# ScalarE row sums: destination of the elementwise output and the semaphore that counts the sums

A Trainium2 kernel in raw Bass, reviewed for correctness before it was run.

## The reference

~~~python
import numpy as np
import jax
import jax.numpy as jnp
def _softmax(x, axis=-1):
    return jax.nn.softmax(x, axis=axis)
def _gelu(x):
    return jax.nn.gelu(x, approximate=True)
def _silu(x):
    return jax.nn.silu(x)
def _sigmoid(x):
    return jax.nn.sigmoid(x)
def _layernorm(x, axis=-1, eps=1e-05):
    m = jnp.mean(x, axis=axis, keepdims=True)
    v = jnp.var(x, axis=axis, keepdims=True)
    return (x - m) / jnp.sqrt(v + eps)
def _scatter_add(tgt, idx, src, axis=0):
    return tgt.at[idx].add(src)
def _segment_sum(src, seg, n):
    return jax.ops.segment_sum(src, seg, n)
kernel_name = 'mk_dlrm_tower_d1_rec_r8_7e560a'
def setup_inputs(seed: int=0):
    np.random.seed(seed)
    _w = jnp.asarray
    def _rec_inputs():
        import jax
        import jax.numpy as jnp
        _tk = jax.random.key(seed)
        dense_ctx = jax.random.normal(jax.random.fold_in(_tk, 190), (512, 16), jnp.float32)
        ids = jnp.stack([jax.random.randint(jax.random.fold_in(_tk, 200 + f), (512,), 0, v, jnp.int32) for f, v in enumerate([1250, 12500, 125000, 12500, 1000, 1250, 1000, 1000, 1250, 12500, 12500, 1250, 12500, 125000, 1000, 125000, 1000, 12500, 1000, 12500, 1000, 12500, 1250, 1250, 1000, 1250, 1000, 1250, 1000, 1250, 1000, 1000])], axis=1)
        tbl_0 = 0.05 * jax.random.normal(jax.random.fold_in(_tk, 500 + 0), (1250, 64), jnp.float32)
        tbl_1 = 0.05 * jax.random.normal(jax.random.fold_in(_tk, 500 + 1), (12500, 64), jnp.float32)
        tbl_2 = 0.05 * jax.random.normal(jax.random.fold_in(_tk, 500 + 2), (125000, 64), jnp.float32)
        tbl_3 = 0.05 * jax.random.normal(jax.random.fold_in(_tk, 500 + 3), (12500, 64), jnp.float32)
        tbl_4 = 0.05 * jax.random.normal(jax.random.fold_in(_tk, 500 + 4), (1000, 64), jnp.float32)
        tbl_5 = 0.05 * jax.random.normal(jax.random.fold_in(_tk, 500 + 5), (1250, 64), jnp.float32)
        tbl_6 = 0.05 * jax.random.normal(jax.random.fold_in(_tk, 500 + 6), (1000, 64), jnp.float32)
        tbl_7 = 0.05 * jax.random.normal(jax.random.fold_in(_tk, 500 + 7), (1000, 64), jnp.float32)
        tbl_8 = 0.05 * jax.random.normal(jax.random.fold_in(_tk, 500 + 8), (1250, 64), jnp.float32)
        tbl_9 = 0.05 * jax.random.normal(jax.random.fold_in(_tk, 500 + 9), (12500, 64), jnp.float32)
        tbl_10 = 0.05 * jax.random.normal(jax.random.fold_in(_tk, 500 + 10), (12500, 64), jnp.float32)
        tbl_11 = 0.05 * jax.random.normal(jax.random.fold_in(_tk, 500 + 11), (1250, 64), jnp.float32)
        tbl_12 = 0.05 * jax.random.normal(jax.random.fold_in(_tk, 500 + 12), (12500, 64), jnp.float32)
        tbl_13 = 0.05 * jax.random.normal(jax.random.fold_in(_tk, 500 + 13), (125000, 64), jnp.float32)
        tbl_14 = 0.05 * jax.random.normal(jax.random.fold_in(_tk, 500 + 14), (1000, 64), jnp.float32)
        tbl_15 = 0.05 * jax.random.normal(jax.random.fold_in(_tk, 500 + 15), (125000, 64), jnp.float32)
        tbl_16 = 0.05 * jax.random.normal(jax.random.fold_in(_tk, 500 + 16), (1000, 64), jnp.float32)
        tbl_17 = 0.05 * jax.random.normal(jax.random.fold_in(_tk, 500 + 17), (12500, 64), jnp.float32)
        tbl_18 = 0.05 * jax.random.normal(jax.random.fold_in(_tk, 500 + 18), (1000, 64), jnp.float32)
        tbl_19 = 0.05 * jax.random.normal(jax.random.fold_in(_tk, 500 + 19), (12500, 64), jnp.float32)
        tbl_20 = 0.05 * jax.random.normal(jax.random.fold_in(_tk, 500 + 20), (1000, 64), jnp.float32)
        tbl_21 = 0.05 * jax.random.normal(jax.random.fold_in(_tk, 500 + 21), (12500, 64), jnp.float32)
        tbl_22 = 0.05 * jax.random.normal(jax.random.fold_in(_tk, 500 + 22), (1250, 64), jnp.float32)
        tbl_23 = 0.05 * jax.random.normal(jax.random.fold_in(_tk, 500 + 23), (1250, 64), jnp.float32)
        tbl_24 = 0.05 * jax.random.normal(jax.random.fold_in(_tk, 500 + 24), (1000, 64), jnp.float32)
        tbl_25 = 0.05 * jax.random.normal(jax.random.fold_in(_tk, 500 + 25), (1250, 64), jnp.float32)
        tbl_26 = 0.05 * jax.random.normal(jax.random.fold_in(_tk, 500 + 26), (1000, 64), jnp.float32)
        tbl_27 = 0.05 * jax.random.normal(jax.random.fold_in(_tk, 500 + 27), (1250, 64), jnp.float32)
        tbl_28 = 0.05 * jax.random.normal(jax.random.fold_in(_tk, 500 + 28), (1000, 64), jnp.float32)
        tbl_29 = 0.05 * jax.random.normal(jax.random.fold_in(_tk, 500 + 29), (1250, 64), jnp.float32)
        tbl_30 = 0.05 * jax.random.normal(jax.random.fold_in(_tk, 500 + 30), (1000, 64), jnp.float32)
        tbl_31 = 0.05 * jax.random.normal(jax.random.fold_in(_tk, 500 + 31), (1000, 64), jnp.float32)
        _rk = jax.random.fold_in(_tk, 7)
        W_top1 = 0.0441942 * jax.random.normal(jax.random.fold_in(_tk, 801), (512, 512), jnp.float32)
        W_top2 = 0.0441942 * jax.random.normal(jax.random.fold_in(_tk, 802), (512, 256), jnp.float32)
        W_top3 = 0.0625 * jax.random.normal(jax.random.fold_in(_tk, 803), (256, 1), jnp.float32)
        b_top1 = jnp.zeros((512,), jnp.float32)
        b_top2 = jnp.zeros((256,), jnp.float32)
        return (dense_ctx, ids, tbl_0, tbl_1, tbl_2, tbl_3, tbl_4, tbl_5, tbl_6, tbl_7, tbl_8, tbl_9, tbl_10, tbl_11, tbl_12, tbl_13, tbl_14, tbl_15, tbl_16, tbl_17, tbl_18, tbl_19, tbl_20, tbl_21, tbl_22, tbl_23, tbl_24, tbl_25, tbl_26, tbl_27, tbl_28, tbl_29, tbl_30, tbl_31, W_top1, b_top1, W_top2, b_top2, W_top3)
    dense_ctx, ids, tbl_0, tbl_1, tbl_2, tbl_3, tbl_4, tbl_5, tbl_6, tbl_7, tbl_8, tbl_9, tbl_10, tbl_11, tbl_12, tbl_13, tbl_14, tbl_15, tbl_16, tbl_17, tbl_18, tbl_19, tbl_20, tbl_21, tbl_22, tbl_23, tbl_24, tbl_25, tbl_26, tbl_27, tbl_28, tbl_29, tbl_30, tbl_31, W_top1, b_top1, W_top2, b_top2, W_top3 = _rec_inputs()
    def _L0_rec_setup():
        import jax, jax.numpy as jnp
        import numpy as np
        key = jax.random.key(seed)
        k1, k2 = jax.random.split(key)
        B, F, D = (512, 32, 64)
        P = F * (F - 1) // 2
        x = jax.random.normal(k1, (B, F, D), dtype=jnp.float32)
        W = jax.random.normal(k2, (P, D, D), dtype=jnp.float32) * (1.0 / np.sqrt(D))
        return {'x': x, 'W': W}
    _L0_rec_all = _L0_rec_setup()
    _L0_rec_in = {k: v for k, v in _L0_rec_all.items() if k in ('W',)}
    del _L0_rec_all
    return {'dense_ctx': dense_ctx, 'ids': ids, 'tbl_0': tbl_0, 'tbl_1': tbl_1, 'tbl_2': tbl_2, 'tbl_3': tbl_3, 'tbl_4': tbl_4, 'tbl_5': tbl_5, 'tbl_6': tbl_6, 'tbl_7': tbl_7, 'tbl_8': tbl_8, 'tbl_9': tbl_9, 'tbl_10': tbl_10, 'tbl_11': tbl_11, 'tbl_12': tbl_12, 'tbl_13': tbl_13, 'tbl_14': tbl_14, 'tbl_15': tbl_15, 'tbl_16': tbl_16, 'tbl_17': tbl_17, 'tbl_18': tbl_18, 'tbl_19': tbl_19, 'tbl_20': tbl_20, 'tbl_21': tbl_21, 'tbl_22': tbl_22, 'tbl_23': tbl_23, 'tbl_24': tbl_24, 'tbl_25': tbl_25, 'tbl_26': tbl_26, 'tbl_27': tbl_27, 'tbl_28': tbl_28, 'tbl_29': tbl_29, 'tbl_30': tbl_30, 'tbl_31': tbl_31, 'W_top1': W_top1, 'b_top1': b_top1, 'W_top2': W_top2, 'b_top2': b_top2, 'W_top3': W_top3, 'L0_rec_W': _L0_rec_in['W']}
def reference(dense_ctx, ids, tbl_0, tbl_1, tbl_2, tbl_3, tbl_4, tbl_5, tbl_6, tbl_7, tbl_8, tbl_9, tbl_10, tbl_11, tbl_12, tbl_13, tbl_14, tbl_15, tbl_16, tbl_17, tbl_18, tbl_19, tbl_20, tbl_21, tbl_22, tbl_23, tbl_24, tbl_25, tbl_26, tbl_27, tbl_28, tbl_29, tbl_30, tbl_31, W_top1, b_top1, W_top2, b_top2, W_top3, L0_rec_W):
    import jax
    import jax.numpy as jnp
    def _L0_rec_ref(x, W):
        import jax, jax.numpy as jnp
        import numpy as np
        F = x.shape[1]
        idx_i, idx_j = np.triu_indices(F, k=1)
        xi = x[:, idx_i, :]
        xj = x[:, idx_j, :]
        left = jnp.einsum('bpd,pde->bpe', xi, W)
        out = jnp.sum(left * xj, axis=-1)
        return out
    e = jnp.stack([tbl_0[ids[:, 0]], tbl_1[ids[:, 1]], tbl_2[ids[:, 2]], tbl_3[ids[:, 3]], tbl_4[ids[:, 4]], tbl_5[ids[:, 5]], tbl_6[ids[:, 6]], tbl_7[ids[:, 7]], tbl_8[ids[:, 8]], tbl_9[ids[:, 9]], tbl_10[ids[:, 10]], tbl_11[ids[:, 11]], tbl_12[ids[:, 12]], tbl_13[ids[:, 13]], tbl_14[ids[:, 14]], tbl_15[ids[:, 15]], tbl_16[ids[:, 16]], tbl_17[ids[:, 17]], tbl_18[ids[:, 18]], tbl_19[ids[:, 19]], tbl_20[ids[:, 20]], tbl_21[ids[:, 21]], tbl_22[ids[:, 22]], tbl_23[ids[:, 23]], tbl_24[ids[:, 24]], tbl_25[ids[:, 25]], tbl_26[ids[:, 26]], tbl_27[ids[:, 27]], tbl_28[ids[:, 28]], tbl_29[ids[:, 29]], tbl_30[ids[:, 30]], tbl_31[ids[:, 31]]], axis=1)
    z = _L0_rec_ref(e, L0_rec_W)
    z = z.reshape(z.shape[0], -1)
    h = jnp.concatenate([z, dense_ctx], axis=1)
    h = jnp.maximum(h @ W_top1 + b_top1, 0.0)
    h = jnp.maximum(h @ W_top2 + b_top2, 0.0)
    y = h @ W_top3
    return y
_drawn_inputs = setup_inputs
def setup_inputs(seed=0):
    import zlib
    import numpy as np
    out = dict(_drawn_inputs(seed))
    spreads = {'b_top1': (0.0, 0.1), 'b_top2': (0.0, 0.1)}
    factors = {}
    for name, (base, spread) in spreads.items():
        noise = np.random.default_rng([zlib.crc32(name.encode()), seed]).standard_normal(out[name].shape)
        drawn = base * np.exp(spread * noise) if base else spread * noise
        out[name] = jnp.asarray(drawn.astype(out[name].dtype))
    for name, factor in factors.items():
        out[name] = (out[name] * factor).astype(out[name].dtype)
    return out
~~~

## The kernel before

This version passed the check below.

~~~python
from contextlib import ExitStack
import numpy as np
import concourse.bass as bass
from concourse import mybir
ALU = mybir.AluOpType
ACT = mybir.ActivationFunctionType
AXIS = mybir.AxisListType
F32 = mybir.dt.float32
I32 = mybir.dt.int32
U32 = mybir.dt.uint32
B, F, D = 512, 32, 64
P = 128
H1, H2 = 512, 256
BT = B // P
NP = F // 2
BANK = 512
GU = 4
PARTS = BT
PB = P
HOT_FIELDS = [4, 6, 7, 14, 16, 18, 20, 24]
FIELDS = [f for f in range(F) if f not in HOT_FIELDS] + HOT_FIELDS
HOT_FROM = NP - len(HOT_FIELDS) // 2
HOT_ROWS, HOT_PER = 1000, 8
HOT_P = HOT_ROWS // HOT_PER
def units(n, *ms):
    return [(n, m) for m in ms]
GROUPS = [
    units(1, 0, None) + units(2, 0, 1),
    units(3, 0, 1, 2, None),
    units(14, 0, 1, 2, 3),
    units(15, 0, 1, 2, 3),
    units(4, 0, 1, 2, 3),
    units(5, 0, 1, 2, 3),
    units(5, 4, None) + units(6, 4, 5),
    units(6, 0, 1, 2, 3),
    units(7, 4, 5, 6, None),
    units(7, 0, 1, 2, 3),
    units(14, 4, 5, 6, 7),
    units(15, 4, 5, 6, 7),
    units(8, 0, 1, 2, 3),
    units(8, 4, 5, 6, 7),
    units(9, 0, 1, 2, 3),
    units(9, 4, 5, 6, 7),
    units(10, 0, 1, 2, 3),
    units(9, 8, None) + units(10, 8, 9),
    units(10, 4, 5, 6, 7),
    units(11, 8, 9, 10, None),
    units(11, 0, 1, 2, 3),
    units(11, 4, 5, 6, 7),
    units(14, 8, 9, 10, 11),
    units(15, 8, 9, 10, 11),
    units(12, 0, 1, 2, 3),
    units(12, 4, 5, 6, 7),
    units(12, 8, 9, 10, 11),
    units(13, 0, 1, 2, 3),
    units(13, 4, 5, 6, 7),
    units(13, 8, 9, 10, 11),
    units(13, 12, None) + units(14, 12, 13),
    units(15, 12, 13, 14, None),
]
NG = len(GROUPS)
ORDER = [
    "t1 h14 h15 h12 2A h13 t4 3A 31C 30C 24A t5 4A t0 28A t6 t3 t8 t7 t2 7C 0C t9 13D t10 12A 10C 6C 18C 5A 8C r4 "
    "s0.13 t11 27C 22A 21A 11C 16C 14C r4 23A 17C 25C 1C 29A 20C r4 26A 19C +t12-15 9A 15D +t4-7 s0.15",
    "11C 31C 8C r4 4A t0-3 2A 3A 6C 28A r1 f0 22A t8-11 7C 26A z0 15C 27C 14C r4 5A 23A 17C 20C 30C 0C r4 12A 10C "
    "24A 19C 25C 16C r4 9A 13C +t0-3 1C +t12-15 21A 18D 29A +t4-7 s1.18",
    "10C 30C r4 28A 3A 31C 25C r2 f1 z1 5A t8-11 23A 2A 27D a0.0 22A 14C 7C 19C 9A 16C r4 s2.27 13P 21A 18C a0.2 "
    "24A 15D 26A 1C 11C 20C r4 s2.15 0C 12A 17C 8C 6C r4 4A +t12-15 29A +t8-11",
    "23A t4-7 21A 19C 10P a0.1 t0-3 29A 15P 31C 1C 17C r4 26A 14P 2A 20P a0.3 4A 3A 27P 9A f2 5A 7D 13D s3.7 z2 "
    "b0 11P 12A a1.0 28A a1.1 22A c0 24A 30C a1.3 0C a1.2 18P 25P 8C 16D s3.13 b1 6C r4 s3.16 c1",
    "r4 f3 z3 a2.0 a2.1 a2.2 a2.3 b2 c2",
]
def steps():
    out = []
    for part, line in enumerate(ORDER):
        for word in line.split():
            at = part + word.count("+")
            kind, rest = word.lstrip("+")[0], word.lstrip("+")[1:]
            if kind == "h":
                out.append(("hot", at, int(rest)))
            elif kind == "t":
                ends = [int(n) for n in rest.split("-")]
                out.append(("turn", at, ends[0], ends[-1] - ends[0] + 1))
            elif kind == "r":
                out.append(("reduce", int(rest)))
            elif kind == "s":
                out.append(("sum",) + tuple(int(n) for n in rest.split(".")))
            elif kind == "f":
                out.append(("fold", int(rest)))
            elif kind == "z":
                out.append(("z", int(rest)))
            elif kind == "a":
                out.append(("l1",) + tuple(int(k) for k in rest.split(".")))
            elif kind in "bc":
                out.append((f"l{2 + (kind == 'c')}", int(rest)))
            else:
                out.append(("main", at, int(word[:-1]), word[-1]))
    return out
STEPS = steps()
WAY = {step[1:3]: step[3] for step in STEPS if step[0] == "main"}
SEQ = [step[:3] if step[0] == "main" else step for step in STEPS if step[0] not in ("reduce", "sum", "fold", "z")]
SLOT = {item: i for i, item in enumerate(SEQ)}
TURN_OF = {(item[1], item[2] + i): item for item in SEQ if item[0] == "turn" for i in range(item[3])}
TURN_OF.update({item[1:]: item for item in SEQ if item[0] == "hot"})
MAINS = [item[1:] for item in SEQ if item[0] == "main"]
GOES = {way: [at for at in MAINS if WAY[at] == way] for way in "CADP"}
HALVED = [at for at in MAINS if WAY[at] in "PQ"]
DVE_SUMS = [step[1:] for step in STEPS if step[0] == "sum"]
COLS_TO = [sum(p <= part for p, _ in GOES["C"]) for part in range(PARTS)]
NACT = len(GOES["A"]) // PARTS
ACT_GROUPS = [g for part, g in GOES["A"] if part == 0]
W_ORDER = [g for part, g in MAINS if part == 0]
GATHERS = [[0, 1, 2, 3, 4, 5, 6, 7, 8, 9, 10, 11], [2, 12, 7, 13, 15, 14, 3, 6, 5, 4, 10, 1, 0, 8, 11, 9], [6, 2, 4, 3, 15,
           1, 12, 13, 0, 14, 7, 5, 10, 8, 11, 9], [10, 2, 9, 4, 0, 15, 6, 13, 12, 14, 11, 8, 5, 7, 3, 1]]
INSIDE = [g for g in range(NG) if any(m is None for _, m in GROUPS[g])]
FIRST = ACT_GROUPS + [g for g in range(NG) if g not in ACT_GROUPS + INSIDE][:16 - NACT]
SECOND = [g for g in range(NG) if g not in FIRST]
PLACE = {g: (c, q) for c, gs in enumerate([FIRST, SECOND]) for q, g in enumerate(gs)}
NZ = 4
def z_place(g, half, i, o):
    c, q = PLACE[g]
    return 32 * (2 * (i % 2) + half) + 2 * q + o, 2 * c + i // 2
FOLDED = [[k for k in range(NZ) if any(WAY[part, g] != "C" and PLACE[g][0] == k // 2 for g in range(NG))]
          for part in range(PARTS)]
LEFT_BUFS = 3
COL_BUFS = 8
ACT_BUFS = 6
DVE_BUFS = 2
POOL_BUFS = 2
ROW_BUFS = 2
SPANS = [slice(0, 2 * PB), slice(2 * PB, 3 * PB), slice(3 * PB, 4 * PB)]
def moving_of(unit, half):
    n, m = unit
    if m is None:
        return n - 1 + half
    return n
def moved(n, m):
    return [n - 1, n] if m is None else [n]
def pair_index(i, j):
    return i * F - i * (i + 1) // 2 + (j - i - 1)
def runs(group):
    out = []
    for i, (n, m) in enumerate(group):
        if m is not None and out and out[-1][3] == n and out[-1][2] is not None:
            out[-1][1] += 1
        else:
            out.append([i, 1, m, n])
    return out
def build(nc, a):
    ctx = ExitStack()
    with ctx:
        def sb(name, shape, dt=F32):
            return ctx.enter_context(nc.sbuf_tensor(name, shape, dt))
        def sem(name):
            return ctx.enter_context(nc.semaphore(name))
        ident = sb("ident", [P, P])
        selector = sb("selector", [P, 62])
        ids = sb("ids", [P, BT, F], I32)
        rows = sb("rows", [P, ROW_BUFS, NP, 2, D])
        xt = sb("xt", [P, 2, NP, PB])
        w = sb("w", [P, NG, GU, P])
        prod_col = sb("prod_col", [P, COL_BUFS, 2, GU, PB])
        prod_act = sb("prod_act", [P, ACT_BUFS, 16, D])
        prod_dve = sb("prod_dve", [P, DVE_BUFS, 16, D])
        dense = sb("dense", [P, 2, B])
        sums = sb("sums", [P, 2, NZ * P])
        prod_pool = sb("prod_pool", [P, POOL_BUFS, 16, D])
        z = sb("z", [P, NZ, B])
        w1 = sb("w1", [P, NZ, H1])
        w2 = sb("w2", [P, H1 // P, H2])
        w3 = sb("w3", [P, H2 // P])
        b1 = sb("b1", [P, H1 // P])
        b2 = sb("b2", [P, H2 // P])
        h1 = sb("h1", [P, H1 // P, 2 * PB])
        h2 = sb("h2", [P, H2 // P, 2 * PB])
        y = sb("y", [1, B])
        row_no = sb("row_no", [HOT_P, HOT_PER], I32)
        row_cast = sb("row_cast", [HOT_P, HOT_PER])
        hot_ids = sb("hot_ids", [P, len(HOT_FIELDS)], I32)
        hot_cast = sb("hot_cast", [P, len(HOT_FIELDS)])
        hot = prod_col[:HOT_P].rearrange("p c h u b -> p (c h u b)").rearrange("p (f k b) -> p f k b", k=HOT_PER, b=PB)
        hot_tables = [t[:HOT_P, i, :].rearrange("p (k d) -> p k d", d=D) for t in (z, w1) for i in range(NZ)]
        left = ctx.enter_context(nc.psum_tensor("left", [P, LEFT_BUFS, 2 * BANK], F32))
        zsum = ctx.enter_context(nc.psum_tensor("zsum", [P, BANK], F32))
        acc = ctx.enter_context(nc.psum_tensor("acc", [P, BANK], F32))
        ids_loaded = sem("ids_loaded")
        hot_ids_loaded = sem("hot_ids_loaded")
        tables_loaded = [sem(f"tables_loaded{n}") for n in range(HOT_FROM, NP)]
        row_no_ready = sem("row_no_ready")
        hot_casts = sem("hot_casts")
        ids_spread = sem("ids_spread")
        hot_made = sem("hot_made")
        rows_loaded = [[sem(f"rows_loaded{s}_{n}") for n in range(NP)] for s in range(ROW_BUFS)]
        w_loaded = [sem(f"w_loaded{c}") for c in range(NG)]
        dense_zero = sem("dense_zero")
        dense_loaded = sem("dense_loaded")
        mlp_loaded = sem("mlp_loaded")
        ident_zero = sem("ident_zero")
        ident_ready = sem("ident_ready")
        selector_zero = sem("selector_zero")
        selector_ready = sem("selector_ready")
        left_done = sem("left_done")
        left_taken = sem("left_taken")
        reduce_done = sem("reduce_done")
        act_added = sem("act_added")
        act_summed = sem("act_summed")
        dve_summed = sem("dve_summed")
        pool_halved = sem("pool_halved")
        pool_summed = sem("pool_summed")
        sums_zero = sem("sums_zero")
        folded = sem("folded")
        z_done = sem("z_done")
        y_stored = sem("y_stored")
        def cols(part):
            return slice(PB * part, PB * part + PB)
        def slot(item):
            return left[:, SLOT[item] % LEFT_BUFS, :]
        def spread(i):
            return (zsum, acc)[i // 4][:HOT_P, PB * (i % 4):PB * (i % 4) + PB]
        def sums_of(part, g):
            c, q = PLACE[g]
            a = sums[:, part % 2, 2 * P * c:2 * P * c + 2 * P]
            return a.rearrange("p (u h r) -> p h u r", u=GU, h=2)[:, :, :, 2 * q:2 * q + 2]
        def gathers(part, n):
            return sum(p % ROW_BUFS == part % ROW_BUFS for p in range(part + 1)) - (
                n >= HOT_FROM and part % ROW_BUFS == 0)
        def count(order, part):
            return sum(p <= part for p, _ in order)
        def summed(part, g):
            way = WAY[part, g]
            if way == "A":
                return act_added, GOES["A"].index((part, g)) + 1
            if way == "P":
                return pool_summed, GOES["P"].index((part, g)) + 1
            return dve_summed, DVE_SUMS.index((part, g)) + 1
        block = ctx.enter_context(nc.Block())
        @block.sync
        def _(sp):
            sp.dma_start(hot_ids[:], a["hot_ids"]).then_inc(hot_ids_loaded, 16)
            sp.dma_start(ids[:], a["ids"].rearrange("(t p) f -> p t f", p=P)).then_inc(ids_loaded, 16)
            for i, f in enumerate(HOT_FIELDS):
                sp.dma_start(hot_tables[i], a[f"tbl_{f}"].rearrange("(p k) d -> p k d", k=HOT_PER)
                             ).then_inc(tables_loaded[i // 2], 16)
            for k, g in enumerate(W_ORDER):
                if k >= 10:
                    sp.wait_ge(rows_loaded[0][GATHERS[0][min((k - 10) // 2 + 1, HOT_FROM - 1)]], 32)
                sp.dma_start(w[:, g, :, :], a["pair_w"][g]).then_inc(w_loaded[g], 16)
            sp.wait_ge(dense_zero, 1)
            for r, u in a["dense_rows"]:
                k = a["dense_rows"].index((r, u))
                sp.dma_start(dense[r:r + 1, u, :], a["dense_t"][k:k + 1, :]).then_inc(dense_loaded, 16)
            sp.wait_ge(left_taken, max(SLOT[item] for item in SEQ if item[0] == "hot") + 1)
            for dst, name in ((w1, "w_top1"), (w2, "w_top2"), (w3, "w_top3"), (b1, "b_top1"), (b2, "b_top2")):
                sp.dma_start(dst[:], a[name]).then_inc(mlp_loaded, 16)
            for i, span in enumerate(SPANS):
                sp.wait_ge(left_taken, SLOT["l3", i] + 1)
                sp.dma_start(a["out"][span, :].rearrange("b o -> o b"), y[:, span]).then_inc(y_stored, 16)
            sp.wait_ge(y_stored, 16 * len(SPANS))
        @block.gpsimd
        def _(pool):
            pool.memset(ident[:], 0.0).then_inc(ident_zero, 1)
            pool.wait_ge(ident_zero, 1)
            pool.affine_select(out=ident[:], in_=ident[:], compare_op=ALU.not_equal, fill=1.0, base=0,
                               pattern=[[-1, P]], channel_multiplier=1).then_inc(ident_ready, 1)
            pool.iota(row_no[:], pattern=[[1, HOT_PER]], base=0, channel_multiplier=HOT_PER).then_inc(row_no_ready, 1)
            pool.wait_ge(ids_loaded, 16)
            for part in range(PARTS):
                if part >= ROW_BUFS:
                    pool.wait_ge(left_taken, max(SLOT["main", part - ROW_BUFS, g] for g in range(NG)) + 1)
                for n in GATHERS[part]:
                    for h in range(2):
                        f = FIELDS[2 * n + h]
                        pool.indirect_dma_start(
                            out=rows[:, part % ROW_BUFS, n, h, :], out_offset=None,
                            in_=a[f"tbl_{f}"],
                            in_offset=bass.IndirectOffsetOnAxis(ap=ids[:, part, f:f + 1].bitcast(U32), axis=0),
                        ).then_inc(rows_loaded[part % ROW_BUFS][n], 16)
            if HALVED:
                pool.wait_ge(sums_zero, 1)
            halved = 0
            for i, (part, g) in enumerate(HALVED):
                pool.wait_ge(left_taken, SLOT["main", part, g] + 1)
                prod = prod_pool[:, i % POOL_BUFS, :, :]
                width = D // 2
                while width > (1 if WAY[part, g] == "P" else D // 8):
                    pool.tensor_tensor(prod[:, :, :width], prod[:, :, :width], prod[:, :, width:2 * width], ALU.add
                                       ).then_inc(pool_halved, 1)
                    halved += 1
                    if width > D // 4 or WAY[part, g] == "P":
                        pool.wait_ge(pool_halved, halved)
                    width //= 2
                if WAY[part, g] == "P":
                    if part >= 2:
                        pool.wait_ge(folded, part - 1)
                    last = prod.rearrange("p (h u o) d -> p h u o d", h=2, o=2)
                    pool.tensor_tensor(sums_of(part, g), last[:, :, :, :, 0], last[:, :, :, :, 1], ALU.add
                                       ).then_inc(pool_summed, 1)
        @block.scalar
        def _(act):
            act.wait_ge(sums_zero, 1)
            act.wait_ge(hot_made, len(HOT_FIELDS))
            for part in range(PARTS):
                if part:
                    act.wait_ge(act_summed, part)
                for j, g in enumerate(g for p, g in GOES["A"] if p == part):
                    act.wait_ge(left_taken, SLOT["main", part, g] + 1)
                    for e in range(16):
                        half, i, o = e // 8, e // 2 % 4, e % 2
                        k = 64 * i + 32 * half + 2 * PLACE[g][1] + o
                        p = prod_act[:, (NACT * part + j) % ACT_BUFS, e, :]
                        op = act.activation(p, p, ACT.Copy, accum_out=acc[:, k:k + 1])
                    op.then_inc(act_added, 1)
                if part >= 2:
                    act.wait_ge(folded, part - 1)
                act.wait_ge(act_added, NACT * (part + 1))
                act.activation(sums[:, part % 2, :2 * P].rearrange("p (k r) -> p k r", r=32)[:, :, :2 * NACT],
                               acc[:, :2 * P].rearrange("p (k r) -> p k r", r=32)[:, :, :2 * NACT],
                               ACT.Copy).then_inc(act_summed, 1)
        @block.vector
        def _(dve):
            dve.memset(selector[:], 0.0).then_inc(selector_zero, 1)
            dve.wait_ge(selector_zero, 1)
            dve.memset(selector[0:D, 30:31], 1.0)
            dve.memset(selector[D:P, 31:32], 1.0).then_inc(selector_ready, 1)
            dve.memset(dense[:], 0.0).then_inc(dense_zero, 1)
            dve.memset(sums[:], 0.0).then_inc(sums_zero, 1)
            dve.wait_ge(row_no_ready, 1)
            dve.tensor_copy(row_cast[:], row_no[:]).then_inc(hot_casts, 1)
            dve.wait_ge(hot_ids_loaded, 16)
            dve.tensor_copy(hot_cast[:], hot_ids[:]).then_inc(hot_casts, 1)
            for i in range(len(HOT_FIELDS)):
                if i == 0:
                    dve.wait_ge(hot_casts, 2)
                if i % 4 == 0:
                    dve.wait_ge(ids_spread, min(i + 4, len(HOT_FIELDS)))
                dve.tensor_tensor(hot[:, i, :, :], spread(i).unsqueeze(1).to_broadcast([HOT_P, HOT_PER, PB]),
                                  row_cast[:].unsqueeze(2).to_broadcast([HOT_P, HOT_PER, PB]), ALU.is_equal
                                  ).then_inc(hot_made, 1)
            def take_hot(item):
                _, part, n = item
                dve.tensor_copy(xt[:, part, n, :], slot(item)[:, :PB]).then_inc(left_taken, 1)
            def take_turned(item):
                _, part, n, count = item
                dve.tensor_copy(xt[:, part % 2, n:n + count, :].rearrange("p n b -> p (n b)"), slot(item)[:, :PB * count]
                                ).then_inc(left_taken, 1)
            def take_row_group(item):
                _, part, g = item
                n, m = GROUPS[g][0]
                way = WAY[part, g]
                ring, bufs, order = {"A": (prod_act, ACT_BUFS, GOES["A"]), "D": (prod_dve, DVE_BUFS, GOES["D"]),
                                     "P": (prod_pool, POOL_BUFS, HALVED), "Q": (prod_pool, POOL_BUFS, HALVED)}[way]
                i = order.index((part, g))
                if i >= bufs:
                    dve.wait_ge(*summed(*order[i - bufs]))
                out = ring[:, i % bufs, :, :]
                for k in range(m, m + GU):
                    if SLOT[TURN_OF[part, k]] > SLOT[item]:
                        dve.wait_ge(rows_loaded[part % ROW_BUFS][k], 32 * gathers(part, k))
                other = rows[:, part % ROW_BUFS, m:m + GU, :, :].rearrange("p m h d -> p (m h d)")
                dve.tensor_tensor(out.rearrange("p (h j) d -> p h (j d)", h=2),
                                  slot(item).rearrange("p (h j) -> p h j", h=2),
                                  other.unsqueeze(1).to_broadcast([P, 2, BANK]), ALU.mult).then_inc(left_taken, 1)
            def take_col_group(item):
                _, part, g = item
                c = GOES["C"].index((part, g))
                if c >= COL_BUFS:
                    dve.wait_ge(reduce_done, c - COL_BUFS + 1)
                turned = max(SLOT[TURN_OF[part, k]] for n, m in GROUPS[g] for k in moved(n, m))
                others = max([SLOT[TURN_OF[part, m]] for n, m in GROUPS[g] if m is not None])
                if others > turned:
                    dve.wait_ge(left_taken, others + 1)
                out = prod_col[:, c % COL_BUFS, :, :, :]
                inp = slot(item).rearrange("p (h u b) -> p h u b", h=2, b=PB)
                for i, count, m, n in runs(GROUPS[g]):
                    if m is None:
                        op = dve.tensor_tensor(out[:, :, i, :], inp[:, :, i, :], xt[:, part % 2, n - 1:n + 1, :],
                                               ALU.mult)
                    else:
                        other = xt[:, part % 2, m:m + count, :].unsqueeze(1).to_broadcast([P, 2, count, PB])
                        op = dve.tensor_tensor(out[:, :, i:i + count, :], inp[:, :, i:i + count, :], other, ALU.mult)
                op.then_inc(left_taken, 1)
            def take_l1(item):
                _, i, k = item
                n = SPANS[i].stop - SPANS[i].start
                dve.tensor_scalar(h1[:, k, :n], slot(item)[:, :n], b1[:, k:k + 1], 0.0, ALU.add, ALU.max
                                  ).then_inc(left_taken, 1)
            def take_l2(item):
                _, i = item
                n = SPANS[i].stop - SPANS[i].start
                for k in range(H2 // P):
                    op = dve.tensor_scalar(h2[:, k, :n], slot(item)[:, BANK * k:BANK * k + n], b2[:, k:k + 1], 0.0,
                                           ALU.add, ALU.max)
                op.then_inc(left_taken, 1)
            def take_l3(item):
                _, i = item
                n = SPANS[i].stop - SPANS[i].start
                dve.tensor_copy(y[:, SPANS[i]], slot(item)[0:1, :n]).then_inc(left_taken, 1)
            def sum_rows(part, g):
                if DVE_SUMS[0] == (part, g):
                    dve.wait_ge(sums_zero, 1)
                if part >= 2:
                    dve.wait_ge(folded, part - 1)
                if WAY[part, g] == "D":
                    dve.wait_ge(left_taken, SLOT["main", part, g] + 1)
                    prod = prod_dve[:, GOES["D"].index((part, g)) % DVE_BUFS, :, :]
                else:
                    i = HALVED.index((part, g))
                    dve.wait_ge(pool_halved, sum(2 if WAY[at] == "Q" else 5 for at in HALVED[:i + 1]))
                    prod = prod_pool[:, i % POOL_BUFS, :, :D // 4]
                dve.tensor_reduce(sums_of(part, g), prod.rearrange("p (h u o) d -> p h u o d", h=2, o=2), AXIS.X, ALU.add
                                  ).then_inc(dve_summed, 1)
            def take_z(part):
                if part == 0:
                    dve.wait_ge(dense_loaded, 16 * NP)
                dve.wait_ge(folded, part + 1)
                dve.tensor_copy(z[:, :2, cols(part)], zsum[:, :2 * PB].rearrange("p (c b) -> p c b", b=PB))
                dve.tensor_tensor(z[:, 2:, cols(part)], zsum[:, 2 * PB:].rearrange("p (c b) -> p c b", b=PB),
                                  dense[:, :, cols(part)], ALU.add).then_inc(z_done, 1)
            for step in STEPS:
                kind = step[0]
                if kind in ("reduce", "fold"):
                    continue
                if kind == "sum":
                    sum_rows(*step[1:])
                    continue
                if kind == "z":
                    take_z(step[1])
                    continue
                item = step[:3] if kind == "main" else step
                if item == ("l1", 0, 0):
                    dve.wait_ge(mlp_loaded, 80)
                dve.wait_ge(left_done, SLOT[item] + 1)
                if kind == "hot":
                    take_hot(item)
                elif kind == "turn":
                    take_turned(item)
                elif kind == "l1":
                    take_l1(item)
                elif kind == "l2":
                    take_l2(item)
                elif kind == "l3":
                    take_l3(item)
                elif step[3] == "C":
                    take_col_group(item)
                else:
                    take_row_group(item)
        @block.tensor
        def _(pe):
            def spread_ids():
                pe.wait_ge(ident_ready, 1)
                pe.wait_ge(hot_casts, 2)
                for i in range(len(HOT_FIELDS)):
                    pe.matmul(spread(i), hot_cast[:, i:i + 1].to_broadcast([P, HOT_P]), ident[:], start=True, stop=True
                              ).then_inc(ids_spread, 1)
            def look_up(item):
                _, part, n = item
                i = 2 * (n - HOT_FROM)
                pe.wait_ge(tables_loaded[n - HOT_FROM], 32)
                pe.wait_ge(hot_made, i + 2)
                for k in range(HOT_PER):
                    for h in range(2):
                        mm = pe.matmul(slot(item)[D * h:D * h + D, :PB], hot_tables[i + h][:, k, :], hot[:, i + h, k, :],
                                       start=(k == 0), stop=(k == HOT_PER - 1), tile_position=(0, D * h))
                mm.then_inc(left_done, 1)
            def turn(item):
                _, part, n, count = item
                for i in range(count):
                    pe.wait_ge(rows_loaded[part % ROW_BUFS][n + i], 32 * gathers(part, n + i))
                    mm = pe.transpose(slot(item)[:, PB * i:PB * i + PB],
                                      rows[:, part % ROW_BUFS, n + i, :, :].rearrange("p h d -> p (h d)"), ident[:])
                mm.then_inc(left_done, 1)
            def row_group(item):
                _, part, g = item
                n = GROUPS[g][0][0]
                for half in range(2):
                    own = slice(D * half, D * half + D)
                    mm = pe.matmul(slot(item)[:, BANK * half:BANK * half + BANK], xt[own, part % 2, n, :],
                                   w[own, g, :, :], start=True, stop=True)
                mm.then_inc(left_done, 1)
            def col_group(item):
                _, part, g = item
                for i, unit in enumerate(GROUPS[g]):
                    for half in range(2):
                        own = slice(D * half, D * half + D)
                        col = BANK * half + PB * i
                        mm = pe.matmul(slot(item)[:, col:col + PB], w[own, g, i, :],
                                       xt[own, part % 2, moving_of(unit, half), :], start=True, stop=True)
                mm.then_inc(left_done, 1)
            def reduce(c):
                part, g = GOES["C"][c]
                pair, q = PLACE[g]
                pe.wait_ge(left_taken, SLOT["main", part, g] + 1)
                first = part == 0 and c == 0 or part > 0 and c == COLS_TO[part - 1]
                if first and part:
                    pe.wait_ge(z_done, part)
                for half in range(2):
                    for odd in range(2):
                        s = 2 * odd + half
                        mm = pe.matmul(zsum[32 * s:32 * s + 32, 2 * PB * pair:2 * PB * pair + 2 * PB],
                                       selector[:, 30 - 2 * q:62 - 2 * q],
                                       prod_col[:, c % COL_BUFS, half, odd::2, :],
                                       start=first, stop=False, tile_position=(0, 32 * s))
                mm.then_inc(reduce_done, 1)
            def fold(part):
                pe.wait_ge(act_summed, part + 1)
                if count(DVE_SUMS, part):
                    pe.wait_ge(dve_summed, count(DVE_SUMS, part))
                if count(GOES["P"], part):
                    pe.wait_ge(pool_summed, count(GOES["P"], part))
                for k in FOLDED[part]:
                    mm = pe.matmul(zsum[:, PB * k:PB * k + PB], sums[:, part % 2, P * k:P * k + P], ident[:],
                                   start=False, stop=(k == FOLDED[part][-1]))
                mm.then_inc(folded, 1)
            def layer1(item):
                _, i, k = item
                pe.wait_ge(mlp_loaded, 80)
                pe.wait_ge(z_done, SPANS[i].stop // PB)
                n = SPANS[i].stop - SPANS[i].start
                for c in range(NZ):
                    mm = pe.matmul(slot(item)[:, :n], w1[:, c, P * k:P * k + P], z[:, c, SPANS[i]],
                                   start=(c == 0), stop=(c == NZ - 1))
                mm.then_inc(left_done, 1)
            def layer2(item):
                _, i = item
                n = SPANS[i].stop - SPANS[i].start
                for o in range(H2 // P):
                    for k in range(H1 // P):
                        if o == 0:
                            pe.wait_ge(left_taken, SLOT["l1", i, k] + 1)
                        mm = pe.matmul(slot(item)[:, BANK * o:BANK * o + n], w2[:, k, P * o:P * o + P], h1[:, k, :n],
                                       start=(k == 0), stop=(k == H1 // P - 1))
                mm.then_inc(left_done, 1)
            def layer3(item):
                _, i = item
                n = SPANS[i].stop - SPANS[i].start
                pe.wait_ge(left_taken, SLOT["l2", i] + 1)
                for k in range(H2 // P):
                    mm = pe.matmul(slot(item)[0:1, :n], w3[:, k:k + 1], h2[:, k, :n],
                                   start=(k == 0), stop=(k == H2 // P - 1))
                mm.then_inc(left_done, 1)
            spread_ids()
            reduced = 0
            for step in STEPS:
                kind = step[0]
                if kind in ("sum", "z"):
                    continue
                if kind == "reduce":
                    for _ in range(step[1]):
                        reduce(reduced)
                        reduced += 1
                    continue
                if kind == "fold":
                    fold(step[1])
                    continue
                item = step[:3] if kind == "main" else step
                if SLOT[item] >= LEFT_BUFS:
                    pe.wait_ge(left_taken, SLOT[item] - LEFT_BUFS + 1)
                if kind == "hot":
                    look_up(item)
                elif kind == "turn":
                    turn(item)
                elif kind == "l1":
                    layer1(item)
                elif kind == "l2":
                    layer2(item)
                elif kind == "l3":
                    layer3(item)
                else:
                    _, part, g, way = step
                    pe.wait_ge(left_taken, max(SLOT[TURN_OF[part, k]] for n, m in GROUPS[g] for k in moved(n, m)) + 1)
                    if part == 0:
                        pe.wait_ge(w_loaded[g], 16)
                    if (part, g) == GOES["C"][0]:
                        pe.wait_ge(selector_ready, 1)
                    if way == "C":
                        col_group(item)
                    else:
                        row_group(item)
def kernel(**inputs):
    import concourse.bacc as bacc
    from concourse.bass_utils import run_bass_kernel_spmd
    w = np.asarray(inputs["L0_rec_W"])
    none = np.zeros((D, D), w.dtype)
    w_top1 = np.asarray(inputs["W_top1"])
    pair_w = np.zeros((NG, P, GU, P), w.dtype)
    row_of = np.zeros((P, NZ), np.int64)
    dense_at = {}
    for g, group in enumerate(GROUPS):
        for i, (n, m) in enumerate(group):
            for half in range(2):
                if m is None:
                    k = n - 1 + half
                    own, others = FIELDS[2 * k + half], [None, None]
                    others[1 - half] = FIELDS[2 * k + 1 - half]
                    place = [len(w) + k] * 2
                else:
                    own, others = FIELDS[2 * n + half], FIELDS[2 * m:2 * m + 2]
                    place = [None, None]
                both = [none, none]
                for o, other in enumerate(others):
                    if other is not None:
                        place[o] = pair_index(min(own, other), max(own, other))
                        both[o] = w[place[o]] if own < other else w[place[o]].T
                pair_w[g, D * half:D * half + D, i] = np.concatenate(both, axis=1)
                for o in range(2):
                    r, c = z_place(g, half, i, o)
                    row_of[r, c] = place[o]
                    if place[o] >= len(w):
                        dense_at[place[o] - len(w)] = (r, c - 2)
    arrays = {f"tbl_{f}": np.asarray(inputs[f"tbl_{f}"]) for f in range(F)}
    arrays["ids"] = np.asarray(inputs["ids"])
    arrays["hot_ids"] = arrays["ids"][:PB, HOT_FIELDS]
    arrays["pair_w"] = pair_w
    arrays["dense_t"] = np.asarray(inputs["dense_ctx"]).T
    arrays["w_top1"] = w_top1[row_of]
    arrays["w_top2"] = np.asarray(inputs["W_top2"]).reshape(H1 // P, P, H2).transpose(1, 0, 2)
    arrays["w_top3"] = np.asarray(inputs["W_top3"]).reshape(H2 // P, P).T
    arrays["b_top1"] = np.asarray(inputs["b_top1"]).reshape(H1 // P, P).T
    arrays["b_top2"] = np.asarray(inputs["b_top2"]).reshape(H2 // P, P).T
    arrays = {k: np.ascontiguousarray(v) for k, v in arrays.items()}
    nc = bacc.Bacc("TRN2", target_bir_lowering=False, num_devices=1)
    aps = {k: nc.dram_tensor(f"{k}_dram", v.shape, mybir.dt.from_np(v.dtype), kind="ExternalInput").ap()
           for k, v in arrays.items()}
    aps["out"] = nc.dram_tensor("out_dram", (B, 1), F32, kind="ExternalOutput").ap()
    aps["dense_rows"] = [dense_at[k] for k in range(NP)]
    build(nc, aps)
    arrays = {f"{k}_dram": v for k, v in arrays.items()}
    return run_bass_kernel_spmd(nc, [arrays], core_ids=[0]).results[0]["out_dram"]
~~~

## The change

ScalarE sums the products of each A row group with sixteen Copy activations, of which only the `accum_out` column matters. The elementwise result used to go back in place into `prod_act` in SBUF. It now goes to a four-slot scratch in the unused upper half of the `acc` PSUM bank, which is the nearer memory for ScalarE. Each activation now increments `act_made`, so that a scratch slot is reused only after its previous writer has finished and VectorE still learns when a product buffer is free.

~~~diff
--- before.py
+++ after.py
@@ -201,9 +201,9 @@
         selector_ready = sem("selector_ready")
         left_done = sem("left_done")
         left_taken = sem("left_taken")
         reduce_done = sem("reduce_done")
-        act_added = sem("act_added")
+        act_made = sem("act_made")
         act_summed = sem("act_summed")
         dve_summed = sem("dve_summed")
         pool_halved = sem("pool_halved")
         pool_summed = sem("pool_summed")
@@ -228,9 +228,9 @@
             return sum(p <= part for p, _ in order)
         def summed(part, g):
             way = WAY[part, g]
             if way == "A":
-                return act_added, GOES["A"].index((part, g)) + 1
+                return act_made, 16 * GOES["A"].index((part, g)) + 16
             if way == "P":
                 return pool_summed, GOES["P"].index((part, g)) + 1
             return dve_summed, DVE_SUMS.index((part, g)) + 1
         block = ctx.enter_context(nc.Block())
@@ -298,8 +298,9 @@
         @block.scalar
         def _(act):
             act.wait_ge(sums_zero, 1)
             act.wait_ge(hot_made, len(HOT_FIELDS))
+            made = 0
             for part in range(PARTS):
                 if part:
                     act.wait_ge(act_summed, part)
                 for j, g in enumerate(g for p, g in GOES["A"] if p == part):
@@ -307,13 +308,16 @@
                     for e in range(16):
                         half, i, o = e // 8, e // 2 % 4, e % 2
                         k = 64 * i + 32 * half + 2 * PLACE[g][1] + o
                         p = prod_act[:, (NACT * part + j) % ACT_BUFS, e, :]
-                        op = act.activation(p, p, ACT.Copy, accum_out=acc[:, k:k + 1])
-                    op.then_inc(act_added, 1)
+                        spill = acc[:, 2 * P + 64 * (made % 4):2 * P + 64 * (made % 4) + 64]
+                        if made >= 4:
+                            act.wait_ge(act_made, made - 3)
+                        op = act.activation(spill, p, ACT.Copy, accum_out=acc[:, k:k + 1]).then_inc(act_made, 1)
+                        made += 1
                 if part >= 2:
                     act.wait_ge(folded, part - 1)
-                act.wait_ge(act_added, NACT * (part + 1))
+                act.wait_ge(act_made, made)
                 act.activation(sums[:, part % 2, :2 * P].rearrange("p (k r) -> p k r", r=32)[:, :, :2 * NACT],
                                acc[:, :2 * P].rearrange("p (k r) -> p k r", r=32)[:, :, :2 * NACT],
                                ACT.Copy).then_inc(act_summed, 1)
         @block.vector
~~~

## The check

The check is the build for the chip, then a run in the instruction-level simulator with its race detector on. The run must end, and the outputs must be finite and agree with the reference within bounds. The ways it can end:

A. it passes
B. a data race: two accesses to the same memory (SBUF, PSUM or DRAM) that nothing orders, a PSUM bank conflict among them
C. a semaphore race: a wait that different increments can meet, or an increment or clear that is not ordered with a wait and can change what the wait sees
D. deadlock or hang: instructions wait on each other for ever, whether the build finds the cycle, the simulator stops, or the run times out
E. NaN or inf turns up in an output or on the way
F. wrong values: finite, but they differ from the reference by more than the check allows
G. a read of memory that was never written or still holds another tile's data, or an access out of bounds
H. the build refuses the kernel: no space, an operand or instruction that the hardware rules do not allow, or a check of the builder such as low-precision accumulation
I. the chip stops the program with an error

## The review, before the run

**Scratch against the sums in `acc`.** The sums sit at `k = 64 * i + 32 * half + 2 * PLACE[g][1] + o`. With i ≤ 3, half ≤ 1, q ≤ 12 and o ≤ 1, the largest k is 249. The scratch starts at `2 * P` = 256 and its last slot ends at 256 + 64·3 + 64 = 512, exactly the end of the bank. There is no overlap and no access out of bounds. `spill` and `p` are both [128, 64] F32, and a 4-byte write to PSUM is legal for ScalarE.

**Reuse of a scratch slot.** This is the place that deserves the least trust. Activation number `made`, counted from 0, writes slot `made % 4`, last used by activation `made - 4`. That one's increment brings `act_made` to `made - 3`, which is the value in `act.wait_ge(act_made, made - 3)`. For example, activation 4 waits for 1, and activation 831 waits for 828, the increment of activation 827 (827 % 4 = 831 % 4 = 3). `made` is set once before the part loop, so the ring stays consistent across parts. The wait always names an activation issued earlier on the same engine, so it cannot block for ever.

**Earlier users of the upper half of `acc`.** `spread(6)` and `spread(7)` put PE results in columns 256 to 511, and VectorE reads them while building `hot`. ScalarE starts after `act.wait_ge(hot_made, len(HOT_FIELDS))`, and VectorE makes those compares only after `ids_spread`. PE writes and VectorE reads of that bank are therefore finished before the first spill. Afterwards only ScalarE touches `acc`; `reduce`, `fold` and `take_z` use `zsum`. No bank conflict between engines arises.

**Reading the sums.** `act.wait_ge(act_made, made)` replaces the wait on thirteen increments per part. `made` is then 208·(part + 1), so every accumulator write has landed before the copy into `sums`. The next part overwrites those columns only after `act.wait_ge(act_summed, part)`. The guard `folded` on the `sums` half is unchanged.

**Release of `prod_act`.** VectorE waits through `summed`, now `16 * index + 16`. `GOES["A"]` is ordered by part, and each of the four parts has the same thirteen A groups, so `NACT` is 13 and group `index` owns activations 16·index to 16·index + 15. The threshold is met exactly when the group's last read is complete. ScalarE's ring index `(NACT * part + j) % ACT_BUFS` equals VectorE's `i % bufs`. ScalarE no longer writes this buffer, so one hazard disappears.

**Semaphore counts.** `act_made` has one incrementing engine, which works in order, and it reaches 832. No clear or second source exists, so no wait can be met by a different increment. Values above 255 were already in use: `dense_loaded` is waited on at 16·16 = 256. No use of `act_added` remains.

**Same-instruction writes.** One activation writes `spill` and `accum_out` in the same bank, but at disjoint columns and from one engine. The collision rule in the Trainium skill's "PSUM — Partial Sum Buffer" page concerns two different engines. `accum_out` already pointed at PSUM before the change; only the main output is new there. A builder rule against both in PSUM is the one thing the code cannot rule out, and no page states one.

**Uninitialised data and numerics.** The scratch is never read. The copy into `sums` reads r < 26 of each 32 columns, and every one is written in each part. The sums use the same F32 values in the same order as before, so results do not change. No later matmul targets `acc`, so its accumulate bits do not matter.

**Deadlock across engines.** `act_made` releases VectorE after the same ScalarE work as before, and `act_summed` still follows the same copy. The dependency graph between engines is unchanged.

Chances: A 94%, B 2%, C 1%, D 0.5%, E 0.25%, F 0.5%, G 0.25%, H 1.25%, I 0.25%.

Forecast: A

## The result

The version passed the check. It also gave the right result on a Trainium2 chip.

## An earlier try

An earlier version of this change failed with a data race:

~~~text
RaceCondition: Single-core race (core 0)
WRITE(acc) without proper synchronization with prior op WRITE(acc) which is Activation instruction #1, but this WRITE is only synchronized with Activation instructions through #0.
Prior Instruction I-640 : ACT Activation wait:S[left_taken]>=5 out=[dt.float32@acc_set+256:[[512, 128], [1, 64]], dt.float32@acc_set:[[512, 128], [1, 1]]] in=[dt.float32@prod_act_set:[[6144, 128], [1, 64]], 0, 1, 0] func=ActivationFunctionType.Copy 
Current Instruction I-644 : ACT Activation out=[dt.float32@acc_set+256:[[512, 128], [1, 64]], dt.float32@acc_set+128:[[512, 128], [1, 1]]] in=[dt.float32@prod_act_set+256:[[6144, 128], [1, 64]], 0, 1, 0] func=ActivationFunctionType.Copy 
~~~

From that version to this one:

~~~diff
--- before.py
+++ after.py
@@ -202,7 +202,7 @@
         left_done = sem("left_done")
         left_taken = sem("left_taken")
         reduce_done = sem("reduce_done")
-        act_added = sem("act_added")
+        act_made = sem("act_made")
         act_summed = sem("act_summed")
         dve_summed = sem("dve_summed")
         pool_halved = sem("pool_halved")
@@ -229,7 +229,7 @@
         def summed(part, g):
             way = WAY[part, g]
             if way == "A":
-                return act_added, GOES["A"].index((part, g)) + 1
+                return act_made, 16 * GOES["A"].index((part, g)) + 16
             if way == "P":
                 return pool_summed, GOES["P"].index((part, g)) + 1
             return dve_summed, DVE_SUMS.index((part, g)) + 1
@@ -297,9 +297,9 @@
                                        ).then_inc(pool_summed, 1)
         @block.scalar
         def _(act):
-            spill = acc[:, 2 * P:].rearrange("p (e d) -> p e d", d=D)
             act.wait_ge(sums_zero, 1)
             act.wait_ge(hot_made, len(HOT_FIELDS))
+            made = 0
             for part in range(PARTS):
                 if part:
                     act.wait_ge(act_summed, part)
@@ -309,11 +309,14 @@
                         half, i, o = e // 8, e // 2 % 4, e % 2
                         k = 64 * i + 32 * half + 2 * PLACE[g][1] + o
                         p = prod_act[:, (NACT * part + j) % ACT_BUFS, e, :]
-                        op = act.activation(spill[:, e % 4, :], p, ACT.Copy, accum_out=acc[:, k:k + 1])
-                    op.then_inc(act_added, 1)
+                        spill = acc[:, 2 * P + 64 * (made % 4):2 * P + 64 * (made % 4) + 64]
+                        if made >= 4:
+                            act.wait_ge(act_made, made - 3)
+                        op = act.activation(spill, p, ACT.Copy, accum_out=acc[:, k:k + 1]).then_inc(act_made, 1)
+                        made += 1
                 if part >= 2:
                     act.wait_ge(folded, part - 1)
-                act.wait_ge(act_added, NACT * (part + 1))
+                act.wait_ge(act_made, made)
                 act.activation(sums[:, part % 2, :2 * P].rearrange("p (k r) -> p k r", r=32)[:, :, :2 * NACT],
                                acc[:, :2 * P].rearrange("p (k r) -> p k r", r=32)[:, :, :2 * NACT],
                                ACT.Copy).then_inc(act_summed, 1)
~~~

## Why

**Reuse of a scratch slot.** This is the riskiest place, and the earlier try decides it. That try wrote the same four 64-column slots through `spill[:, e % 4, :]`, with one increment per sixteen activations (`op.then_inc(act_added, 1)`) and no wait inside the `e` loop.

The race detector named two writes of `acc_set+256`. One reads `prod_act_set` and puts its sum in column 0. The other reads `prod_act_set+256` and puts its sum in column 128.

An input offset of 256 is four rows of D = 64, so the second write is trip e = 4. There `i` is 2, and `64 * i` gives 128 when `PLACE[g][1]` is 0. The first is trip e = 0 of the same group. Group 2, the first in `ACT_GROUPS`, has that place, and its `SLOT` is 4, which agrees with `wait:S[left_taken]>=5`.

Both writes come from ScalarE in program order, and the detector still refused them. Program order on ScalarE was not accepted as an order between these two writes.

**What orders them now.** Each summing activation increments `act_made`, and `act.wait_ge(act_made, made - 3)` stands before every activation from number 4 on. Number 4 waits for 1, which is the completion of number 0, the last user of its slot. Number 16, the first of the second group, waits for 13, which covers number 12, again in slot 0.

Since 16 is a multiple of 4, `made % 4` and `e % 4` choose the same slots. The addressing did not change; the increments and waits did.

Had the wait been `made - 4`, number 4 would wait for 0 and the reported pair would be open again. Had it been `made + 1`, ScalarE would wait for the increment of the activation that stands behind the wait, and stop. Neither was run.

**Why the in-place form needed none of this.** Each activation wrote its own input row `p`, and within a part each sum has its own column. No two activations between waits wrote the same bytes. Sending the discarded result to a small ring created the write-after-write pair.

**Release of `prod_act`.** VectorE overwrites a buffer after `return act_made, 16 * GOES["A"].index((part, g)) + 16`. Counting `ORDER` gives thirteen A groups in each of the first four lines, one for each part, so group `index` owns increments 16·index + 1 to 16·index + 16. Leaving the old `index + 1` would have released the first group's buffer after one of sixteen reads, a race between VectorE's write and ScalarE's reads (not run).

**The sums.** `act.wait_ge(act_made, made)` asks for 208, 416, 624 and 832 before the copies into `sums`. The next part overwrites the columns only after `act.wait_ge(act_summed, part)`. The largest sum column is 64·3 + 32 + 2·12 + 1 = 249, below the scratch at 256.

**Earlier users of the bank.** `spread(6)` and `spread(7)` occupy columns 256 to 511. `act.wait_ge(hot_made, len(HOT_FIELDS))` holds ScalarE until VectorE has finished all eight compares that read `spread`. After that only ScalarE uses `acc`.

**Not settled.** No run shows a ring of another depth, or an increment on every fourth activation only. The earlier try shows one reported pair, not every pair that may have been open. No timing is shown, so nothing says whether the move to PSUM pays for 832 increments and their waits.

## On a chip

This version was run on a Trainium2 chip and gave the right result, so the pass is not the only evidence. No chip run of the earlier try is shown, so nothing shows whether its unordered scratch writes would do harm there; the scratch is never read.

## The review in hindsight

The forecast was right. The deciding step was the one marked as least trusted: "That one's increment brings `act_made` to `made - 3`, which is the value in `act.wait_ge(act_made, made - 3)`." The earlier try failed on exactly this pair of writes, with the same slots and without that wait.

The review also checked the other places a small slip could reach: the new threshold in `summed`, the 208 increments per part, and the former use of columns 256 to 511 by `spread`. Its count of thirteen A groups in each part agrees with `ORDER`.

It did not say that the ring brought in a hazard that the in-place form lacked, nor that program order on ScalarE alone would not satisfy the detector. That would have explained why the wait is needed, but the conclusion did not depend on it. The doubt over `accum_out` and the main output both lying in PSUM is closed by the pass.

## What to carry to other kernels

When a discarded result is moved from its own place into a small shared scratch, look for two writes to the same slot, even when one engine issues both and nobody reads the bytes. Here the race detector refused program order between two such ScalarE writes, and passed the version with a semaphore wait between them. For a ring of n slots, work out the wait for the first reuse and check that it names the completion of that slot's last user. When a semaphore changes from one increment per group to one per instruction, rescale every wait on it, including those on other engines.
